# A change to a kernel

A Trainium2 kernel in Tile. Each change is traced through the code before it is run; then its result is given, and at the end why.

## The inputs

From the reference program:

~~~python
kernel_name = 'mk_gps_d2_gnn_r16_37ac4c'
~~~

The reference program's inputs, by name, type and shape:

~~~text
x: float32 [3125, 256]
src: int32 [103125]
dst: int32 [103125]
edge_type_8: int32 [103125]
L0_gnn_theta_w: float32 [256, 256]
L0_gnn_theta_b: float32 [256]
L0_gnn_phi_w: float32 [256, 256]
L0_gnn_phi_b: float32 [256]
L0_mix_W_qkv: float32 [256, 768]
L0_mix_b_qkv: float32 [768]
L0_mix_W_out: float32 [256, 256]
L0_mix_b_out: float32 [256]
L0_ffn_Wr: float32 [256, 8]
L0_ffn_br: float32 [8]
L0_ffn_W1: float32 [8, 256, 512]
L0_ffn_b1: float32 [8, 512]
L0_ffn_W2: float32 [8, 512, 256]
L0_ffn_b2: float32 [8, 256]
L0_ffn_gamma: float32 [256]
L0_ffn_beta: float32 [256]
L1_gnn_basis: float32 [4, 256, 256]
L1_gnn_comp: float32 [8, 4]
L1_gnn_loop_w: float32 [256, 256]
L1_gnn_h_bias: float32 [256]
L1_gnn_ln_gamma: float32 [256]
L1_gnn_ln_beta: float32 [256]
L1_mix_W_qkv: float32 [256, 384]
L1_mix_W_out: float32 [128, 256]
L1_mix_b_out: float32 [256]
L1_ffn_gamma: float32 [256]
L1_ffn_beta: float32 [256]
L1_ffn_Wr: float32 [256, 8]
L1_ffn_br: float32 [8]
L1_ffn_W1: float32 [8, 256, 512]
L1_ffn_b1: float32 [8, 512]
L1_ffn_W2: float32 [8, 512, 256]
L1_ffn_b2: float32 [8, 256]
~~~

## The kernel

This version passes the check below. Parts that the changes do not touch are left out, as marked.

~~~python
import math
from collections import deque
from contextlib import ExitStack
import concourse.bass as bass
import concourse.tile as tile
from concourse import mybir
from concourse.bass import ds
from concourse.masks import make_identity
from concourse._compat import with_exitstack
F32 = mybir.dt.float32
BF16 = mybir.dt.bfloat16
I32 = mybir.dt.int32
# ... lines 13 to 15 left out
PSUM = bass.MemoryType.PSUM
DRAM = bass.MemoryType.DRAM
P = 128
D = 256
# ... lines 20 to 28 left out
EPS = 1e-5
NX = 8
# ... lines 31 to 38 left out
GROUPS = tuple(range(a, b) for a, b in zip(CUTS, CUTS[1:]))
CUTS1 = (25, 22, 18, 14, 10, 6, 3, 1, 0)
GROUPS1 = tuple(range(b, a) for a, b in zip(CUTS1, CUTS1[1:]))
def rows(t):
    return LAST if t == NT - 1 else P
def chunks(n, most):
    k = -(-n // most)
    at = [n * i // k for i in range(k + 1)]
    return list(zip(at, at[1:]))
@with_exitstack
def gps_kernel(ctx: ExitStack, tc: tile.TileContext, a, out):
    nc = tc.nc
    V, S, G, PE = nc.vector, nc.scalar, nc.gpsimd, nc.tensor
    dram = ctx.enter_context(tc.tile_pool(name="dram", bufs=1, space=DRAM))
    keep = ctx.enter_context(tc.tile_pool(name="keep", bufs=1))
    small = ctx.enter_context(tc.tile_pool(name="small", bufs=6))
    work = ctx.enter_context(tc.tile_pool(name="work", bufs=2))
    ps_mm = ctx.enter_context(tc.tile_pool(name="ps_mm", bufs=4, space=PSUM))
    ps_tr = ctx.enter_context(tc.tile_pool(name="ps_tr", bufs=2, space=PSUM))
# ... lines 58 to 71 left out
    ident = keep.tile([P, P], F32, name="ident")
    make_identity(nc, ident)
    ones = keep.tile([P, P], F32, name="ones")
    V.memset(ones, 1.0)
    ones_row = ones[0:1, :]
# ... lines 77 to 86 left out
    before = keep.tile([P, NX, NX], F32, name="before")
    G.iota(before, pattern=[[1, NX], [-1, NX]], base=0, channel_multiplier=0, allow_small_or_imprecise_dtypes=True)
    V.tensor_scalar(before, before, 0.0, None, op0=ALU.is_gt)
# ... lines 90 to 95 left out
        S.dma_start(t, bass.AP(tensor=ap.tensor, offset=ap.offset, ap=[[0, P], [1, n]]))
# ... lines 97 to 104 left out
        V.bn_stats(out=st, in_=src)
        V.bn_aggr(out=mv, in_=st)
    def rstd(mv, rs):
        V.tensor_scalar(rs, mv[:, :, 1], EPS, None, op0=ALU.add)
        S.activation(rs, rs, AF.Sqrt)
        V.reciprocal(rs, rs)
    def normalize(dst, src, mv, rs):
        V.tensor_scalar(dst, src, mv[:, 0:1], rs, op0=ALU.subtract, op1=ALU.mult)
# ... lines 113 to 117 left out
    def to_xT(t, src):
        pt = ps_tr.tile([P, 2, P], F32, name="pt")
        for c in range(2):
            PE.transpose(pt[:, c, :], src[:, c * P : (c + 1) * P], ident)
        S.copy(xT[:, :, t * P : (t + 1) * P], pt)
    def tok_mm(ps, w, t, start=True, stop=True, lhs=None):
        lhs = xT if lhs is None else lhs
        for c in range(2):
            PE.matmul(
                ps, lhs[:, c, t * P : (t + 1) * P], w[:, c, :], start=start and c == 0, stop=stop and c == 1
            )
# ... lines 129 to 132 left out
    def top2(lg, nt, pool):
        gt = pool.tile([P, nt, NX, NX], F32, name="t2_gt")
# ... lines 135 to 138 left out
        V.tensor_tensor(gt, other, mine, op=ALU.is_gt)
        V.tensor_tensor(eq, other, mine, op=ALU.is_equal)
        V.tensor_tensor(eq, eq, before[:, None, :, :].to_broadcast(sh), op=ALU.mult)
        V.tensor_tensor(gt, gt, eq, op=ALU.add)
        rank = pool.tile([P, nt, NX], F32, name="t2_rank")
        V.reduce_sum(rank, gt, axis=AX.X)
        mx = pool.tile([P, nt, 1], F32, name="t2_mx")
        V.reduce_max(mx, lg, axis=AX.X)
        w = pool.tile([P, nt, NX], F32, name="t2_w")
        V.tensor_tensor(w, lg, mx.to_broadcast([P, nt, NX]), op=ALU.subtract)
        S.activation(w, w, AF.Exp)
        sel = pool.tile([P, nt, NX], F32, name="t2_sel")
        V.tensor_scalar(sel, rank, 1.5, None, op0=ALU.is_lt)
        V.tensor_tensor(w, w, sel, op=ALU.mult)
        sm = pool.tile([P, nt, 1], F32, name="t2_sum")
        V.reduce_sum(sm, w, axis=AX.X)
        V.reciprocal(sm, sm)
        V.tensor_tensor(w, w, sm.to_broadcast([P, nt, NX]), op=ALU.mult)
        return w, rank
    def softmax8(dst, src, pool):
        mx = pool.tile([P, 1], F32, name="s8_mx")
        V.reduce_max(mx, src, axis=AX.X)
        V.tensor_scalar(dst, src, mx, None, op0=ALU.subtract)
        sm = pool.tile([P, 1], F32, name="s8_sm")
        S.activation(dst, dst, AF.Exp, accum_out=sm)
        V.reciprocal(sm, sm)
        V.tensor_scalar(dst, dst, sm, None, op0=ALU.mult)
# ... lines 166 to 173 left out
    def general():
# ... lines 175 to 233 left out
            pc = ps_mm.tile([P, 512], F32, name="mm")
            PE.matmul(pc[:, :NT], upto, cnt, start=True, stop=True)
            ptot = ps_mm.tile([P, 512], F32, name="mm")
# ... lines 237 to 246 left out
        def sort_edges(dst_i):
# ... lines 248 to 251 left out
            with tc.tile_pool(name="srt", bufs=1) as sp:
                with tc.tile_pool(name="srt_h", bufs=1) as ep:
# ... lines 254 to 259 left out
                with tc.For_i(0, EPAD, P) as e0:
# ... lines 261 to 266 left out
                    pr = ps_tr.tile([P, 2, P], F32, name="pt")
                    PE.transpose(pr[:, 0, :], df.to_broadcast([P, P]), ident)
                    same = sp.tile([P, P], F32, name="same")
# ... lines 270 to 301 left out
                gt = gp.tile([P, GK, D], F32, name="gt")
# ... lines 303 to 313 left out
        def carry_over(last, ctl, op0, op1, neut):
            pt = ps_tr.tile([P, 2, P], F32, name="pt")
            for c in range(2):
                PE.transpose(pt[:, c, :], last[:, c * P : (c + 1) * P], ident)
# ... lines 318 to 320 left out
            pb = ps_tr.tile([P, 2, P], F32, name="pt")
            for c in range(2):
                PE.transpose(pb[:, c, :], sc[:, c, :], ident)
# ... lines 324 to 327 left out
        with ExitStack() as l0x:
# ... lines 329 to 340 left out
            with tc.tile_pool(name="e0", bufs=1) as e0p:
# ... lines 342 to 352 left out
                pl_ = ps_tr.tile([P, 2, P], F32, name="pt")
                PE.transpose(pl_[:, 0, :], dst_f[:, TE - 1 : TE].to_broadcast([P, P]), ident)
# ... lines 355 to 359 left out
                def node_index():
                    with tc.tile_pool(name="nix", bufs=1) as ep:
# ... lines 362 to 371 left out
                        for name, v in (("c_last", le), ("c_first", st)):
# ... lines 373 to 377 left out
                            chunk_of.append(r)
# ... lines 379 to 385 left out
                def mix_tile(t):
# ... lines 387 to 389 left out
                    pq = ps_mm.tile([P, 512], F32, name="mm")
                    tok_mm(pq, w_qkv[:, :, :512], t, stop=False)
                    PE.matmul(pq, ones_row, b_qkv[:, :512], start=False, stop=True)
                    pvv = ps_mm.tile([P, 512], F32, name="mm")
                    tok_mm(pvv[:, :D], w_qkv[:, :, 512:], t, stop=False)
                    PE.matmul(pvv[:, :D], ones_row, b_qkv[:, 512:], start=False, stop=True)
# ... lines 396 to 404 left out
                    V.reciprocal(ss, ss)
# ... lines 406 to 410 left out
                    S.activation(s4, s4, AF.Sqrt)
                    V.tensor_scalar(s4, s4, 1e-12, None, op0=ALU.max)
                    V.reciprocal(s4, s4)
                    V.tensor_tensor(s4, s4, ss[:, 0:1], op=ALU.mult)
                    V.tensor_scalar(q2, q2, s4, None, op0=ALU.mult)
                    pt = ps_tr.tile([P, 2, P], F32, name="pt")
                    for c in range(2):
                        PE.transpose(pt[:, c, :], q2[:, c * P : (c + 1) * P], ident)
# ... lines 419 to 432 left out
                        pw = ps_mm.tile([P, 512], F32, name="mm")
# ... lines 434 to 438 left out
                    pr = ps_mm.tile([P, 512], F32, name="mm")
# ... lines 440 to 442 left out
                def mix_end():
                    rn = m0.tile([P, D], F32, name="rn", bufs=1)
                    S.activation(rn, pnk[0], AF.Sqrt)
                    V.tensor_scalar(rn, rn, 1e-12, None, op0=ALU.max)
                    V.reciprocal(rn, rn)
# ... lines 448 to 453 left out
                        pu = ps_mm.tile([P, 512], F32, name="mm")
# ... lines 455 to 460 left out
                for t in range(NT):
                    fill.setdefault(1 + t, []).append(lambda t=t: mix_tile(t))
                fill.setdefault(30, []).append(node_index)
                with tc.tile_pool(name="m0", bufs=2) as m0, tc.tile_pool(name="gp0", bufs=2) as gp:
                    last = edge_pass(gp, btab[:], src_i, pen, ALU.min, ALU.max, fill)
                    carry_over(last, c_pen, ALU.min, ALU.max, 0)
            fin = l0x.enter_context(tc.tile_pool(name="fin0", bufs=3))
            pmean = ps_acc.tile([P, D], F32, name="pmean", tag="acc1")
            mv1 = gk.tile([P, NT, 2], F32, name="mv")
            rs1 = gk.tile([P, NT], F32, name="rs")
            for g in range(5):
                tiles = range(5 * g, 5 * g + 5)
                for t in tiles:
                    mg = fin.tile([P, D], F32, name="mg")
                    gather(mg, hist[:], idx_l[:, t : t + 1])
                    cg = fin.tile([P, D], F32, name="cg")
                    gather(cg, carry[:], idx_c[:, t : t + 1])
                    pa = ps_mm.tile([P, 512], F32, name="mm")
                    tok_mm(pa[:, :D], th_T, t, stop=False)
                    PE.matmul(pa[:, :D], ones_row, b_gnn, start=False, stop=True)
                    pm = ps_mm.tile([P, 512], F32, name="mm")
                    tok_mm(pm[:, :D], w_vo, t, stop=False)
                    for c in range(2):
                        PE.matmul(pm[:, :D], xt_q[:, t, c, :], u_mix[:, c, :], start=False, stop=False)
                    PE.matmul(pm[:, :D], ones_row, b_mix, start=False, stop=True)
                    V.scalar_tensor_tensor(mg, mg, pen_n[:, t : t + 1], cg, op0=ALU.min, op1=ALU.max)
                    V.tensor_tensor(mg, mg, pa[:, :D], op=ALU.add)
                    V.scalar_tensor_tensor(x[:, t, :], mg, 0.0, x[:, t, :], op0=ALU.max, op1=ALU.add)
# ... lines 489 to 491 left out
                rstd(mv1[:, s, :], rs1[:, s])
                for t in tiles:
                    normalize(xt_tok[:, t, :], x[:, t, :], mv1[:, t, :], rs1[:, t : t + 1])
# ... lines 495 to 497 left out
        with ExitStack() as f0x:
# ... lines 499 to 525 left out
            V.reciprocal(sc, sc)
# ... lines 527 to 580 left out
            rs2 = gk.tile([P, NT], F32, name="rs")
            for g in range(7):
# ... lines 583 to 585 left out
                for i in range(2):
                    for f in range(FC):
                        ph = ps_mm.tile([P, 512], F32, name="mm")
# ... lines 589 to 593 left out
                        S.activation(hT[:, i, f, :n], ph[:, :n], AF.Gelu, bias=b1[:, i, f : f + 1])
# ... lines 595 to 597 left out
                for j, t in enumerate(tiles):
                    py = ps_mm.tile([P, 512], F32, name="mm")
# ... lines 600 to 608 left out
                rstd(mvz[:, :k, :], rsz[:, :k])
                for j, t in enumerate(tiles):
                    normalize(z[:, j, :], z[:, j, :], mvz[:, j, :], rsz[:, j : j + 1])
# ... lines 612 to 616 left out
                rstd(mv2[:, s, :], rs2[:, s])
                for t in tiles:
                    xn = work.tile([P, D], F32, name="xn")
                    normalize(xn, x[:, t, :], mv2[:, t, :], rs2[:, t : t + 1])
                    to_xT(t, xn)
                    hs = f0m.tile([P, NX * D], F32, name="hs")
                    for b in range(4):
                        ph = ps_mm.tile([P, 512], F32, name="mm")
                        tok_mm(ph, w_rel[:, :, b * 512 : (b + 1) * 512], t)
                        evac(b, hs[:, b * 512 : (b + 1) * 512], ph)
                    nc.sync.dma_start(htab[t * P : (t + 1) * P, :], hs)
        with ExitStack() as l1x:
            l1w = l1x.enter_context(tc.tile_pool(name="l1w", bufs=1))
# ... lines 630 to 655 left out
                    pq = ps_mm.tile([P, 512], F32, name="mm")
# ... lines 657 to 662 left out
            def att_softmax():
# ... lines 664 to 666 left out
                V.reciprocal(ksum, ksum)
                V.tensor_scalar(ksum, ksum, 32.0**-0.5, None, op0=ALU.mult)
            def att_ctx(t):
                r = rows(t)
                pvv = ps_mm.tile([P, 512], F32, name="mm")
                tok_mm(pvv[:, :P], w1qkv[:, :, 2 * P :], t)
                vs = l1w.tile([P, P], F32, name="vs1", bufs=2)
                V.tensor_copy(vs, pvv[:, :P])
                pt = ps_tr.tile([P, 2, P], F32, name="pt")
                PE.transpose(pt[:r, 0, :], kT[:, t * P : t * P + r], ident)
# ... lines 677 to 682 left out
                pm = ps_mm.tile([P, 512], F32, name="mm")
# ... lines 684 to 686 left out
            for g in range(7):
                fill.setdefault(1 + g, []).append(lambda g=g: att_qk(g))
            fill.setdefault(8, []).append(att_softmax)
            for t in range(NT):
                fill.setdefault(9 + t, []).append(lambda t=t: att_ctx(t))
            fill.setdefault(9 + NT, []).append(att_end)
            with tc.tile_pool(name="gp1", bufs=2) as gp:
# ... lines 694 to 697 left out
            fin = l1x.enter_context(tc.tile_pool(name="fin1", bufs=3))
            wf = gk.tile([P, NT, NX], F32, name="wf")
            lg1 = fin.tile([P, NT, NX], F32, name="lg1", bufs=1)
            for g in range(5):
                tiles = range(5 * g, 5 * g + 5)
                hh = fin.tile([P, 5, D], F32, name="hh", bufs=2)
                mvh = [small.tile([P, 5, 2], F32, name=f"mvh{i}") for i in range(3)]
                rsh = [small.tile([P, 5], F32, name=f"rsh{i}") for i in range(3)]
                for j, t in enumerate(tiles):
                    mg = fin.tile([P, D], F32, name="mg")
                    gather(mg, hist[:], idx_l[:, t : t + 1])
                    cg = fin.tile([P, D], F32, name="cg")
                    gather(cg, carry[:], idx_c[:, t : t + 1])
                    pa = ps_mm.tile([P, 512], F32, name="mm")
                    tok_mm(pa[:, :D], w_loop, t, stop=False)
                    PE.matmul(pa[:, :D], ones_row, b_h, start=False, stop=True)
                    V.scalar_tensor_tensor(mg, mg, valid[:, t : t + 1], cg, op0=ALU.mult, op1=ALU.add)
                    V.tensor_tensor(mg, mg, pa[:, :D], op=ALU.add)
                    xn = work.tile([P, D], F32, name="xn")
                    normalize(xn, x[:, t, :], mv2[:, t, :], rs2[:, t : t + 1])
                    V.tensor_tensor(mg, mg, xn, op=ALU.add)
                    S.activation(hh[:, j, :], mg, AF.Gelu)
                    stats(hh[:, j, :], mvh[0][:, j, :])
                rstd(mvh[0], rsh[0])
                for j, t in enumerate(tiles):
                    h = hh[:, j, :]
                    pm = ps_mm.tile([P, 512], F32, name="mm")
                    PE.matmul(pm[:, :D], qT[:, t * P : (t + 1) * P], m_att, start=True, stop=False)
                    PE.matmul(pm[:, :D], ones_row, b1o, start=False, stop=True)
                    normalize(h, h, mvh[0][:, j, :], rsh[0][:, j : j + 1])
# ... lines 728 to 731 left out
                    stats(x[:, t, :], mvh[1][:, j, :])
                rstd(mvh[1], rsh[1])
                for j, t in enumerate(tiles):
                    h = hh[:, j, :]
                    normalize(h, x[:, t, :], mvh[1][:, j, :], rsh[1][:, j : j + 1])
                    stats(h, mvh[2][:, j, :])
                rstd(mvh[2], rsh[2])
                for j, t in enumerate(tiles):
                    h = hh[:, j, :]
                    normalize(h, h, mvh[2][:, j, :], rsh[2][:, j : j + 1])
# ... lines 742 to 744 left out
                    pl = ps_mm.tile([P, 512], F32, name="mm")
                    tok_mm(pl[:, :NX], wr1, t, stop=False)
                    PE.matmul(pl[:, :NX], ones_row, br1, start=False, stop=True)
                    V.tensor_copy(lg1[:, t, :], pl[:, :NX])
            with tc.tile_pool(name="t2", bufs=1) as t2p:
                w_full, _ = top2(lg1, NT, t2p)
                V.tensor_copy(wf, w_full)
        with tc.tile_pool(name="f1", bufs=2) as f1:
            b2a = f1.tile([NX, D], F32, name="b2a", bufs=1)
            nc.sync.dma_start(b2a, a["f1_b2"])
            for e in range(NX):
# ... lines 756 to 759 left out
                for g in range(7):
                    tiles = range(4 * g, min(4 * g + 4, NT))
                    n = len(tiles) * P
                    if e == 0:
                        for t in tiles:
                            pt = ps_tr.tile([P, 2, P], F32, name="pt")
                            PE.transpose(pt[:NX, 0, :], wf[:, t, :], ident)
                            wT = f1.tile([NX, P], F32, name="wT")
                            S.copy(wT, pt[:NX, 0, :])
                            pb = ps_mm.tile([P, 512], F32, name="mm")
# ... lines 770 to 772 left out
                    for f in range(FC):
                        ph = ps_mm.tile([P, 512], F32, name="mm")
# ... lines 775 to 779 left out
                        S.activation(hT[:, f, :n], ph[:, :n], AF.Gelu, bias=b1[:, f : f + 1])
                    for j, t in enumerate(tiles):
                        py = ps_mm.tile([P, 512], F32, name="mm")
# ... lines 783 to 804 left out
    with tc.tile_pool(name="pre", bufs=1) as pre, tc.tile_pool(name="bsp", bufs=2) as bsp:
# ... lines 806 to 808 left out
        with nc.allow_non_contiguous_dma(reason="the first destination of each block of edges"):
# ... lines 810 to 828 left out
        for j in range(7):
            pt = ps_tr.tile([P, 2, P], F32, name="pt")
            PE.transpose(pt[:, 0, :], blk_f[:, j : j + 1].to_broadcast([P, P]), ident)
# ... lines 832 to 854 left out
        V.tensor_copy(nxt_row[:, : P - 1], ident[:, 1:])
        nxt_col = pre.tile([P, P], F32, name="nxt_col")
        V.memset(nxt_col, 0.0)
        V.tensor_copy(nxt_col[:, P - 1 : P], ident[:, 0:1])
        pe_ = ps_mm.tile([P, 512], F32, name="mm")
# ... lines 860 to 863 left out
        V.scalar_tensor_tensor(idx2, src_i, float(NX), typ_i, op0=ALU.mult, op1=ALU.add)
# ... lines 865 to 869 left out
        V.tensor_scalar(real, dval, float(NN), None, op0=ALU.is_lt)
# ... lines 871 to 873 left out
        V.tensor_tensor(dg, dg, real, op=ALU.mult)
# ... lines 875 to 877 left out
        V.tensor_tensor(key, key, real, op=ALU.mult)
# ... lines 879 to 893 left out
            pc = ps_mm.tile([P, 512], F32, name="mm")
            PE.matmul(pc[:, : c1 - c0], ones_b, hot_1[:, c0:c1], start=True, stop=True)
            S.copy(all_[:, c0:c1], pc[:, : c1 - c0])
            pc = ps_mm.tile([P, 512], F32, name="mm")
# ... lines 898 to 903 left out
        V.tensor_tensor(cum, cum, all_, op=ALU.subtract)
        V.tensor_tensor(cum, cum, own, op=ALU.add)
        V.tensor_tensor(cum, cum, hot_1, op=ALU.mult)
# ... lines 907 to 912 left out
        V.tensor_scalar(r_hi, r_i, 7, None, op0=ALU.logical_shift_right)
# ... lines 914 to 924 left out
        for k, v in enumerate((st[:, :NT], dg, dval)):
            V.tensor_tensor(val[:, :, k, :], hi_oh, v[:, :, None].to_broadcast(sh), op=ALU.mult)
        pi = ps_mm.tile([P, 512], F32, name="mm")
# ... lines 928 to 943 left out
        V.tensor_tensor(room, deg, room, op=ALU.is_gt)
        V.reduce_sum(bad[:, 0:1], room, axis=AX.X)
        big = pre.tile([P, TE], F32, name="big")
        V.tensor_tensor(big, dst_i, nxt_i, op=ALU.is_gt)
        V.reduce_sum(bad[:, 1:2], big, axis=AX.X)
        pc = ps_mm.tile([P, 512], F32, name="mm")
# ... lines 950 to 955 left out
        V.tensor_tensor(w_b, w_b, th0, op=ALU.subtract)
        mv0 = keep.tile([P, NT, 2], F32, name="mv")
        rs0 = keep.tile([P, NT], F32, name="rs")
        for g in range(5):
# ... lines 960 to 962 left out
            rstd(mv0[:, s, :], rs0[:, s])
            bs = bsp.tile([P, 5, D], F32, name="bs")
            for t in range(5 * g, 5 * g + 5):
                xn = work.tile([P, D], F32, name="xn")
                normalize(xn, x[:, t, :], mv0[:, t, :], rs0[:, t : t + 1])
                to_xT(t, xn)
                pb = ps_mm.tile([P, 512], F32, name="mm")
                tok_mm(pb[:, :D], w_b, t)
# ... lines 971 to 975 left out
    def fast():
# ... lines 977 to 981 left out
        def edge_pass(gp, table, idx, op, bg, after, groups, most, pace):
            credit = 0.0
            for g, tiles in enumerate(groups):
                accs = []
                for t in tiles:
                    acc = accp.tile([P, D], F32, name="acc")
                    for i, (k0, k1) in enumerate(chunks(STEPS[t], most)):
                        m = k1 - k0
                        gt = gp.tile([P, most, D], F32, name="gt")
# ... lines 991 to 1001 left out
                        credit = min(credit, 0.0) + pace * (k1 - k0) if bg else 0.0
                        while bg and credit > 0.0:
                            cost, job = bg.popleft()
                            job()
                            credit -= cost
                    accs.append(acc)
                after(g, tiles, accs)
            while bg:
                bg.popleft()[1]()
# ... lines 1011 to 1015 left out
        with ExitStack() as l0x:
            l0w = l0x.enter_context(tc.tile_pool(name="l0w", bufs=1))
            idx1 = l0w.tile([P, NT, W], I32, name="idx1")
            with tc.tile_pool(name="raw", bufs=1) as rp:
# ... lines 1020 to 1043 left out
            def nodes_in(g):
                s = slice(5 * g, 5 * g + 5)
                mv = small.tile([P, 5, 2], F32, name="mv5")
                rs = small.tile([P, 5], F32, name="rs5")
# ... lines 1048 to 1050 left out
                rstd(mv, rs)
                for t in range(5 * g, 5 * g + 5):
                    xn = work.tile([P, D], F32, name="xn")
                    normalize(xn, x[:, t, :], mv[:, t - 5 * g, :], rs[:, t - 5 * g : t - 5 * g + 1])
# ... lines 1055 to 1057 left out
            def mix_tile(t):
# ... lines 1059 to 1061 left out
                pq = ps_mm.tile([P, 512], F32, name="mm")
                tok_mm(pq, w_qkv[:, :, :512], t, stop=False)
                PE.matmul(pq, ones_row, b_qkv[:, :512], start=False, stop=True)
                pvv = ps_mm.tile([P, 512], F32, name="mm")
                tok_mm(pvv[:, :D], w_qkv[:, :, 512:], t, stop=False)
                PE.matmul(pvv[:, :D], ones_row, b_qkv[:, 512:], start=False, stop=True)
# ... lines 1068 to 1076 left out
                V.reciprocal(ss, ss)
# ... lines 1078 to 1082 left out
                S.activation(s4, s4, AF.Sqrt)
                V.tensor_scalar(s4, s4, 1e-12, None, op0=ALU.max)
                V.reciprocal(s4, s4)
                V.tensor_tensor(s4, s4, ss[:, 0:1], op=ALU.mult)
                V.tensor_scalar(q2, q2, s4, None, op0=ALU.mult)
                pt = ps_tr.tile([P, 2, P], F32, name="pt")
                for c in range(2):
                    PE.transpose(pt[:, c, :], q2[:, c * P : (c + 1) * P], ident)
# ... lines 1091 to 1104 left out
                    pw = ps_mm.tile([P, 512], F32, name="mm")
# ... lines 1106 to 1110 left out
                pr = ps_mm.tile([P, 512], F32, name="mm")
# ... lines 1112 to 1114 left out
            def mix_end():
                rn = m0.tile([P, D], F32, name="rn", bufs=1)
                S.activation(rn, pnk[0], AF.Sqrt)
                V.tensor_scalar(rn, rn, 1e-12, None, op0=ALU.max)
                V.reciprocal(rn, rn)
# ... lines 1120 to 1125 left out
                    pu = ps_mm.tile([P, 512], F32, name="mm")
# ... lines 1127 to 1133 left out
            def fin0(tiles, accs):
# ... lines 1135 to 1137 left out
                for j, t in enumerate(tiles):
                    mg = accs[j]
                    pa = ps_mm.tile([P, 512], F32, name="mm")
                    tok_mm(pa[:, :D], th_T, t, stop=False)
                    PE.matmul(pa[:, :D], ones_row, b_gnn, start=False, stop=True)
                    pm = ps_mm.tile([P, 512], F32, name="mm")
                    tok_mm(pm[:, :D], w_vo, t, stop=False)
                    for c in range(2):
                        PE.matmul(pm[:, :D], xt_q[:, t, c, :], u_mix[:, c, :], start=False, stop=False)
                    PE.matmul(pm[:, :D], ones_row, b_mix, start=False, stop=True)
                    V.tensor_tensor(mg, mg, pa[:, :D], op=ALU.add)
                    V.scalar_tensor_tensor(x[:, t, :], mg, 0.0, x[:, t, :], op0=ALU.max, op1=ALU.add)
                    V.tensor_tensor(x[:, t, :], x[:, t, :], pm[:, :D], op=ALU.add)
                    stats(x[:, t, :], mv1[:, j, :])
                rstd(mv1[:, :k, :], rs1[:, :k])
                for j, t in enumerate(tiles):
                    if t == 0:
                        pmean[0] = ps_acc.tile([P, D], F32, name="pmean", tag="acc1")
                    normalize(xt_tok[:, t, :], x[:, t, :], mv1[:, j, :], rs1[:, j : j + 1])
# ... lines 1157 to 1159 left out
            bg = deque([(6.0, mix_weights)])
            for g in range(5):
                bg.append((18.0, lambda g=g: nodes_in(g)))
                for t in range(5 * g, 5 * g + 5):
                    bg.append((7.0, lambda t=t: mix_tile(t)))
            bg.append((6.0, mix_end))
            def after0(g, tiles, accs):
                bg.append((7.0 * len(tiles), lambda: fin0(tiles, accs)))
# ... lines 1168 to 1170 left out
            edge_pass(gp, btab[:], idx1, ALU.max, bg, after0, GROUPS, 8, 1.35)
        mv2 = keep.tile([P, NT, 2], F32, name="mv")
        rs2 = keep.tile([P, NT], F32, name="rs")
        with ExitStack() as f0x:
# ... lines 1175 to 1203 left out
            V.reciprocal(sc, sc)
# ... lines 1205 to 1257 left out
            def experts(tiles):
# ... lines 1259 to 1261 left out
                for i in range(2):
                    for f in range(FC):
                        ph = ps_mm.tile([P, 512], F32, name="mm")
# ... lines 1265 to 1269 left out
                        S.activation(hT[:, i, f, :n], ph[:, :n], AF.Gelu, bias=b1[:, i, f : f + 1])
                z = f0m.tile([P, 4, D], F32, name="z0")
                mvz = small.tile([P, 4, 2], F32, name="mvz")
                for j, t in enumerate(tiles):
                    py = ps_mm.tile([P, 512], F32, name="mm")
# ... lines 1275 to 1283 left out
            def tables(tiles, z, mvz):
                k = len(tiles)
                rsz = small.tile([P, 4], F32, name="rsz")
                rstd(mvz[:, :k, :], rsz[:, :k])
                for j, t in enumerate(tiles):
                    normalize(z[:, j, :], z[:, j, :], mvz[:, j, :], rsz[:, j : j + 1])
# ... lines 1290 to 1294 left out
                rstd(mv2[:, s, :], rs2[:, s])
                for t in tiles:
                    xn = work.tile([P, D], F32, name="xn")
                    normalize(xn, x[:, t, :], mv2[:, t, :], rs2[:, t : t + 1])
                    to_xT(t, xn)
                    hs = f0m.tile([P, NX * D], F32, name="hs")
                    for b in range(4):
                        ph = ps_mm.tile([P, 512], F32, name="mm")
                        tok_mm(ph, w_rel[:, :, b * 512 : (b + 1) * 512], t)
# ... lines 1304 to 1310 left out
            for i, tiles in enumerate(fours):
# ... lines 1312 to 1315 left out
        with ExitStack() as l1x:
            l1w = l1x.enter_context(tc.tile_pool(name="l1w", bufs=1))
            w_lu = l1w.tile([P, 2, 2 * D], F32, name="w_lu")
            nc.sync.dma_start(w_lu[:, :, :D], a["loop_w"].rearrange("(c p) n -> p c n", p=P))
            for c in range(2):
                d = w_lu[:, c, c * P : (c + 1) * P]
                V.tensor_tensor(d, d, ident, op=ALU.add)
            b_lu = l1w.tile([1, 2 * D], F32, name="b_lu")
            S.dma_start(b_lu[:, :D], a["h_bias"].rearrange("(o n) -> o n", o=1))
            S.dma_start(b_lu[:, D:], a["m1_bout"].rearrange("(o n) -> o n", o=1))
# ... lines 1326 to 1332 left out
            S.dma_start(br1, a["f1_br"].rearrange("(e o) -> e o", o=1))
            b2a = l1w.tile([NX, D], F32, name="b2a")
            S.dma_start(b2a, a["f1_b2"])
            b1 = l1w.tile([P, NX, FC], F32, name="b1")
            S.dma_start(b1, a["f1_b1"].rearrange("(e p) f -> p e f", p=P))
            wf = l1w.tile([P, NT, NX], F32, name="wf")
            gp = l1x.enter_context(tc.tile_pool(name="gp1", bufs=5))
            fin = l1x.enter_context(tc.tile_pool(name="fin1", bufs=1))
            f1 = l1x.enter_context(tc.tile_pool(name="f1", bufs=3))
            wp = l1x.enter_context(tc.tile_pool(name="wp", bufs=1))
            w1s, w2s = [None] * NX, [None] * NX
            def load_expert(e, pool):
                w1s[e] = mat_load(f"w1_{e}", a["f1_W1"][e], pool, F, nc.sync)
                w2s[e] = mat_load(f"w2_{e}", a["f1_W2"][e], pool, D, nc.sync)
            for e in range(5):
                load_expert(e, wp)
            kx = ExitStack()
            kp = kx.enter_context(tc.tile_pool(name="kp", bufs=1))
            w1qkv = mat_load("w1qkv", a["m1_qkv"], kp, 3 * P, nc.sync)
            w1o = kp.tile([P, D], F32, name="w1o")
            nc.sync.dma_start(w1o, a["m1_out"])
            bet1 = row_load("bet1", a["g1_beta"], D, kp)
            V.tensor_tensor(b_lu[:, D:], b_lu[:, D:], bet1, op=ALU.add)
            kT = kp.tile([P, NPAD], F32, name="kT")
            kmax = kp.tile([P, 1], F32, name="kmax")
            ksum = kp.tile([P, 1], F32, name="ksum")
            blocks = kp.tile([P, P], F32, name="blocks")
            V.memset(blocks, 0.0)
            for h in range(4):
                V.memset(blocks[32 * h : 32 * h + 32, 32 * h : 32 * h + 32], 1.0)
            pctx = ps_acc.tile([P, P], F32, name="pctx", tag="acc2")
            def att_k(g):
                n = min(512, NPAD - 512 * g)
                pq = ps_mm.tile([P, 512], F32, name="mm")
                for c in range(2):
                    PE.matmul(
                        pq[:, :n], w1qkv[:, c, P : 2 * P], xT[:, c, 512 * g : 512 * g + n],
                        start=(c == 0), stop=(c == 1),
                    )
                S.copy(kT[:, 512 * g : 512 * g + n], pq[:, :n])
            def att_softmax():
                V.reduce_max(kmax, kT[:, :NN], axis=AX.X)
                V.tensor_scalar(kmax, kmax, -1.0, None, op0=ALU.mult)
                S.activation(kT[:, :NN], kT[:, :NN], AF.Exp, bias=kmax, accum_out=ksum)
                V.reciprocal(ksum, ksum)
                V.tensor_scalar(ksum, ksum, 32.0**-0.5, None, op0=ALU.mult)
            def att_ctx(t):
                r = rows(t)
                pvv = ps_mm.tile([P, 512], F32, name="mm")
                tok_mm(pvv[:, :P], w1qkv[:, :, 2 * P :], t)
                vs = kp.tile([P, P], F32, name="vs1", bufs=2)
                S.copy(vs, pvv[:, :P])
                pt = ps_tr.tile([P, 2, P], F32, name="pt")
                PE.transpose(pt[:r, 0, :], kT[:, t * P : t * P + r], ident)
                ks = kp.tile([P, P], F32, name="ks1", bufs=2)
                S.copy(ks[:r, :], pt[:r, 0, :])
                PE.matmul(pctx, vs[:r, :], ks[:r, :], start=(t == 0), stop=(t == NT - 1))
            def att_end():
                cx = kp.tile([P, P], F32, name="cx")
                V.tensor_tensor(cx, pctx, blocks, op=ALU.mult)
                pm = ps_mm.tile([P, 512], F32, name="mm")
                PE.matmul(pm[:, :D], cx, w1o, start=True, stop=True)
                m_att = kp.tile([P, D], F32, name="m_att")
                V.tensor_scalar(m_att, pm[:, :D], ksum, None, op0=ALU.mult)
                pt = ps_tr.tile([P, 2, P], F32, name="pt")
                for c in range(2):
                    PE.transpose(pt[:, c, :], w1qkv[:, c, :P], ident)
                wqT = kp.tile([P, 2, P], F32, name="wqT")
                S.copy(wqT, pt)
                for c in range(2):
                    pu = ps_mm.tile([P, 512], F32, name="mm")
                    PE.matmul(pu[:, :D], wqT[:, c, :], m_att, start=True, stop=True)
                    V.tensor_copy(w_lu[:, c, D:], pu[:, :D])
                kx.close()
                wl = l1x.enter_context(tc.tile_pool(name="wl", bufs=1))
                for e in range(5, NX):
                    load_expert(e, wl)
            class Group:
                def __init__(self, tiles, accs):
                    self.tiles, self.accs = tiles, accs
# ... lines 1413 to 1436 stand in the diff
                        V.scalar_tensor_tensor(
# ... lines 1438 to 1455 stand in the diff
                        for j in range(k):
                            PE.transpose(pt[:, j * P : (j + 1) * P], self.hh[:, j, c * P : (c + 1) * P], ident)
                        S.activation(
                            xT[:, c, self.at0 : self.at0 + n], pt[:, :n], AF.Identity,
                            bias=betf[:, c : c + 1], scale=gamf[:, c : c + 1],
                        )
                    pl = ps_mm.tile([P, 512], F32, name="mm")
                    for c in range(2):
                        PE.matmul(
                            pl[:NX, :n], wr1[:, c, :], xT[:, c, self.at0 : self.at0 + n],
                            start=(c == 0), stop=(c == 1),
# ... lines 1467 to 1477 stand in the diff
                    pt = ps_tr.tile([P, 512], F32, name="pt")
                    for j, t in enumerate(self.tiles):
                        PE.transpose(pt[:NX, j * P : (j + 1) * P], wf[:, t, :], ident)
                    self.wT = fin.tile([NX, 4 * P], F32, name="wT")
                    S.copy(self.wT[:, : self.k * P], pt[:NX, : self.k * P])
                def hidden(self, e):
                    n, at0 = self.n, self.at0
                    hT = self.hT[e] = f1.tile([P, FC, 4 * P], F32, name="hT1")
                    for f in range(FC):
                        ph = ps_mm.tile([P, 512], F32, name="mm")
                        for c in range(2):
                            PE.matmul(
                                ph[:, :n], w1s[e][:, c, f * P : (f + 1) * P], xT[:, c, at0 : at0 + n],
                                start=(c == 0), stop=(c == 1),
                            )
                        S.activation(hT[:, f, :n], ph[:, :n], AF.Gelu, bias=b1[:, e, f : f + 1])
                    wb = self.wb[e] = ps_tr.tile([P, 512], F32, name="pt")
                    PE.matmul(
                        wb[:, :n], ident[:NX, e : e + 1].to_broadcast([NX, P]), self.wT[:, :n], start=True, stop=True
                    )
                def share(self, e):
                    n, hT = self.n, self.hT[e]
                    wb = self.wb.pop(e)
                    V.tensor_tensor(
                        hT[:, :, :n], hT[:, :, :n], wb[:, None, :n].to_broadcast([P, FC, n]), op=ALU.mult
                    )
                def outputs(self, e):
                    n, hT = self.n, self.hT.pop(e)
                    if e == 0:
                        self.py = [ps_acc.tile([P, 512], F32, name=f"py{c}", tag=f"acc{c + 1}") for c in range(2)]
                        for c in range(2):
                            PE.matmul(
                                self.py[c][:, :n], b2a[:, c * P : (c + 1) * P], self.wT[:, :n], start=True, stop=False
                            )
                    for c in range(2):
                        for f in range(FC):
                            PE.matmul(
# ... lines 1515 to 1531 stand in the diff
                        else:
                            for j, t in enumerate(two):
                                d = x[: rows(t), t, :]
                                V.tensor_tensor(d, d, pt[: rows(t), j * D : (j + 1) * D], op=ALU.add)
                def step(self, i):
                    if i < NX:
                        self.hidden(i)
                    if 1 <= i <= NX:
                        self.share(i - 1)
                    if i >= 2:
# ... lines 1542 to 1552 stand in the diff
                    scatter(out, id_i[:r, t : t + 1], x[:r, t, :])
            bg = deque()
            for g in range(7):
                bg.append((1.6, lambda g=g: att_k(g)))
            bg.append((6.0, att_softmax))
            for t in range(NT):
                bg.append((1.7, lambda t=t: att_ctx(t)))
            bg.append((6.0, att_end))
# ... lines 1561 to 1572 stand in the diff
                if len(done) > 3:
                    leave(done.popleft())
            with tc.manual_schedule(engines={mybir.EngineType.DVE, mybir.EngineType.Pool}):
                edge_pass(gp, htab.rearrange("n (r d) -> (n r) d", r=NX), idx2, ALU.add, bg, after1, GROUPS1, 4, 1.0)
                for tiles in done:
                    leave(tiles)
        fx.close()
    unfit = nc.values_load(flag[0:1, 0:1])
    with tc.If(unfit > 0) as branch:
        general()
    with branch.Else():
        fast()
def _layouts(i):
    import numpy as np
    def padded(v, n, fill):
        w = np.full((n, 1), fill, v.dtype)
        w[: len(v), 0] = v
        return w
    def cols(b):
        e = b.shape[0]
        return b.reshape(e, FC, P).transpose(0, 2, 1).reshape(e * P, FC)
    return {
        "x": i["x"],
        "dst": padded(i["dst"], EPAD + 1, NN),
        "src": padded(i["src"], EPAD, 0),
        "typ": padded(i["edge_type_8"], EPAD, 0),
        "th_T": i["L0_gnn_theta_w"].T,
        "th_b": i["L0_gnn_theta_b"],
        "ph_T": i["L0_gnn_phi_w"].T,
        "ph_b": i["L0_gnn_phi_b"],
        "m0_qkv": i["L0_mix_W_qkv"],
        "m0_bqkv": i["L0_mix_b_qkv"],
        "m0_vT": i["L0_mix_W_qkv"][:, 2 * D :].T,
        "m0_out": i["L0_mix_W_out"],
        "m0_bout": i["L0_mix_b_out"],
        "f0_WrT": i["L0_ffn_Wr"].T.reshape(-1),
        "f0_br": i["L0_ffn_br"],
        "f0_W1": i["L0_ffn_W1"].reshape(NX * D, F),
        "f0_b1": cols(i["L0_ffn_b1"]),
        "f0_W2": i["L0_ffn_W2"].reshape(NX * F, D),
        "f0_b2": i["L0_ffn_b2"],
        "f0_gamma": i["L0_ffn_gamma"],
        "f0_beta": i["L0_ffn_beta"],
        "basis": i["L1_gnn_basis"],
        "comp": i["L1_gnn_comp"].reshape(-1),
        "loop_w": i["L1_gnn_loop_w"],
        "h_bias": i["L1_gnn_h_bias"],
        "g1_gamma": i["L1_gnn_ln_gamma"],
        "g1_beta": i["L1_gnn_ln_beta"],
        "m1_qkv": i["L1_mix_W_qkv"],
        "m1_out": i["L1_mix_W_out"],
        "m1_bout": i["L1_mix_b_out"],
        "f1_gamma": i["L1_ffn_gamma"],
        "f1_beta": i["L1_ffn_beta"],
        "f1_Wr": i["L1_ffn_Wr"],
        "f1_br": i["L1_ffn_br"],
        "f1_W1": i["L1_ffn_W1"],
        "f1_b1": cols(i["L1_ffn_b1"]),
        "f1_W2": i["L1_ffn_W2"],
        "f1_b2": i["L1_ffn_b2"],
    }
def kernel(**inputs):
    import numpy as np
    import concourse.bacc as bacc
    from concourse.bass_utils import run_bass_kernel_spmd
    nc = bacc.Bacc("TRN2", target_bir_lowering=False, num_devices=1)
    arrays, args = {}, {}
    for name, v in _layouts({k: np.asarray(v) for k, v in inputs.items()}).items():
        v = np.ascontiguousarray(v)
        arrays[f"in_{name}_dram"] = v
        args[name] = nc.dram_tensor(
            f"in_{name}_dram", v.shape, mybir.dt.from_np(v.dtype), kind="ExternalInput"
        ).ap()
    out = nc.dram_tensor("out_0_dram", (NN, D), F32, kind="ExternalOutput").ap()
    with tile.TileContext(nc) as tc:
        gps_kernel(tc, args, out)
    r = run_bass_kernel_spmd(nc, [arrays], core_ids=[0])
    return r.results[0]["out_0_dram"]
~~~

## The check

Each version is built for the chip and then run in the instruction-level simulator with its race detector on. The run must end, and the outputs must be finite and agree with the reference within bounds. A version can fail by a data race, a semaphore race, a deadlock, NaN or inf, wrong values, a read of memory that it has not written, or a refusal by the build. The simulator fills memory that was never written with NaN and refuses most reads of bytes that still belong to an earlier tile. Tile gives a tile its slot at its first write; tiles of one tag take their slots in the order in which the code first writes them, while other ready work may be reordered; a deadlock over slots is found when the kernel is built. The race detector takes semaphore waits and drains, with what follows from them, as order. Queue order serves between TensorE's matmuls and transposes, except in the row-tile case below; on another engine it does not order a compute instruction's write after an earlier compute instruction's read, whatever the distance. It also counts as data races, when nothing orders them, two engines on one PSUM bank and 32-partition quadrant, reads included; two matmuls from different row tiles of one tiling mode into one bank and quadrant; and two Pool instructions in which different Q7 cores both read or both write the same 16 partitions, the cores being counted from each operand's start partition. A wait on an engine's compute instruction covers its earlier compute instructions. Most reads of SBUF or PSUM bytes last written under another tensor's name are refused, padding included.

## Change 1, to the kernel above

~~~diff
--- before.py
+++ after.py
@@ -1413,24 +1413,41 @@
                     self.k, self.s = len(tiles), slice(tiles[0], tiles[-1] + 1)
                     self.at0, self.n = tiles[0] * P, sum(rows(t) for t in tiles)
                     self.hT, self.wb = {}, {}
-                def sums(self):
-                    k = self.k
+                def loops(self, a, b):
+                    for j in range(a, min(b, self.k)):
+                        pa = self.pa[j] = ps_mm.tile([P, 512], F32, name="mm")
+                        tok_mm(pa, w_lu, self.tiles[j], stop=False)
+                        PE.matmul(pa, ones_row, b_lu, start=False, stop=True)
+                def gelus(self, a, b):
+                    for j in range(a, min(b, self.k)):
+                        t, mg, pa = self.tiles[j], self.accs[j], self.pa.pop(j)
+                        V.tensor_tensor(mg, mg, pa[:, :D], op=ALU.add)
+                        V.tensor_tensor(x[:, t, :], x[:, t, :], pa[:, D:], op=ALU.add)
+                        S.activation(self.hh[:, j, :], mg, AF.Gelu)
+                def sums_a(self):
                     self.hh = fin.tile([P, 4, D], F32, name="hh")
                     self.mvh = [small.tile([P, 4, 2], F32, name=f"mvh{i}") for i in range(2)]
                     self.rsh = [small.tile([P, 4], F32, name=f"rsh{i}") for i in range(3)]
-                    for j, t in enumerate(self.tiles):
-                        mg = self.accs[j]
-                        pa = ps_mm.tile([P, 512], F32, name="mm")
-                        tok_mm(pa, w_lu, t, stop=False)
-                        PE.matmul(pa, ones_row, b_lu, start=False, stop=True)
-                        V.tensor_tensor(mg, mg, pa[:, :D], op=ALU.add)
-                        V.tensor_tensor(x[:, t, :], x[:, t, :], pa[:, D:], op=ALU.add)
-                        S.activation(self.hh[:, j, :], mg, AF.Gelu)
+                    self.pa = {}
+                    self.loops(0, 2)
+                def sums_b(self):
+                    self.gelus(0, 2)
+                    self.loops(2, 4)
+                def sums_c(self):
+                    self.gelus(2, 4)
+                def root(self, rs):
+                    V.tensor_scalar(rs, rs, EPS, None, op0=ALU.add)
+                    S.activation(rs, rs, AF.Sqrt)
+                def states_a(self):
+                    k = self.k
                     for j in range(k):
                         stats(self.hh[:, j, :], self.mvh[0][:, j, :])
-                    rstd(self.mvh[0][:, :k, :], self.rsh[0][:, :k])
-                def states(self):
+                    rs = self.rsh[0][:, :k]
+                    V.tensor_copy(rs, self.mvh[0][:, :k, 1])
+                    self.root(rs)
+                def states_b(self):
                     k, mvh, rsh = self.k, self.mvh, self.rsh
+                    V.reciprocal(rsh[0][:, :k], rsh[0][:, :k])
                     for j, t in enumerate(self.tiles):
                         h = self.hh[:, j, :]
                         V.scalar_tensor_tensor(h, h, mvh[0][:, j, 0:1], gam1, op0=ALU.subtract, op1=ALU.mult)
@@ -1438,18 +1455,21 @@
                             x[:, t, :], h, rsh[0][:, j : j + 1], x[:, t, :], op0=ALU.mult, op1=ALU.add
                         )
                         stats(x[:, t, :], mvh[1][:, j, :])
-                    rs, var = rsh[1][:, :k], mvh[1][:, :k, 1]
-                    rstd(mvh[1][:, :k, :], rs)
-                    v2 = rsh[2][:, :k]
+                    V.tensor_copy(rsh[1][:, :k], mvh[1][:, :k, 1])
+                    self.root(rsh[1][:, :k])
+                def states_c(self):
+                    k, v2, rs = self.k, self.rsh[2][:, : self.k], self.rsh[1][:, : self.k]
+                    V.reciprocal(rs, rs)
                     V.tensor_tensor(v2, rs, rs, op=ALU.mult)
-                    V.tensor_tensor(v2, v2, var, op=ALU.mult)
-                    V.tensor_scalar(v2, v2, EPS, None, op0=ALU.add)
-                    S.activation(v2, v2, AF.Sqrt)
+                    V.tensor_tensor(v2, v2, self.mvh[1][:, :k, 1], op=ALU.mult)
+                    self.root(v2)
+                def states_d(self):
+                    k, v2, rs = self.k, self.rsh[2][:, : self.k], self.rsh[1][:, : self.k]
                     V.reciprocal(v2, v2)
                     V.tensor_tensor(rs, rs, v2, op=ALU.mult)
                     for j, t in enumerate(self.tiles):
-                        normalize(self.hh[:, j, :], x[:, t, :], mvh[1][:, j, :], rsh[1][:, j : j + 1])
-                def routes(self):
+                        normalize(self.hh[:, j, :], x[:, t, :], self.mvh[1][:, j, :], rs[:, j : j + 1])
+                def routes_a(self):
                     k, n = self.k, self.k * P
                     for c in range(2):
                         pt = ps_tr.tile([P, 512], F32, name="pt")
@@ -1467,11 +1487,13 @@
                         )
                     lgT = fin.tile([NX, 4 * P], F32, name="lgT")
                     S.activation(lgT[:, :n], pl[:NX, :n], AF.Identity, bias=br1)
-                    pt = ps_tr.tile([P, 512], F32, name="pt")
+                    self.pt = ps_tr.tile([P, 512], F32, name="pt")
                     for j in range(k):
-                        PE.transpose(pt[:, j * NX : (j + 1) * NX], lgT[:, j * P : (j + 1) * P], ident[:NX, :NX])
+                        PE.transpose(self.pt[:, j * NX : (j + 1) * NX], lgT[:, j * P : (j + 1) * P], ident[:NX, :NX])
+                def routes_b(self):
+                    k = self.k
                     lg1 = fin.tile([P, 4, NX], F32, name="lg1")
-                    V.tensor_copy(lg1[:, :k, :], pt[:, : k * NX].rearrange("p (j e) -> p j e", e=NX))
+                    V.tensor_copy(lg1[:, :k, :], self.pt[:, : k * NX].rearrange("p (j e) -> p j e", e=NX))
                     w_full, _ = top2(lg1[:, :k, :], k, fin)
                     V.tensor_copy(wf[:, self.s, :], w_full)
                 def shares(self):
@@ -1515,17 +1537,22 @@
                                 self.py[c][:, :n], w2s[e][:, f, c * P : (c + 1) * P], hT[:, f, :n],
                                 start=False, stop=(e == NX - 1 and f == FC - 1),
                             )
-                def end(self):
+                def end_a(self):
                     yT = fin.tile([P, 2, 4 * P], F32, name="yT")
                     for c in range(2):
                         S.copy(yT[:, c, : self.n], self.py[c][:, : self.n])
+                    self.back = []
                     for j0 in range(0, self.k, 2):
                         pt = ps_tr.tile([P, 512], F32, name="pt")
+                        self.back.append(pt)
                         two = self.tiles[j0 : j0 + 2]
                         for j, t in enumerate(two):
                             r, at = rows(t), (j0 + j) * P
                             for c in range(2):
                                 PE.transpose(pt[:r, j * D + c * P : j * D + (c + 1) * P], yT[:, c, at : at + r], ident)
+                def end_b(self):
+                    for j0, pt in zip(range(0, self.k, 2), self.back):
+                        two = self.tiles[j0 : j0 + 2]
                         if rows(two[-1]) == P:
                             d = x[:, two[0] : two[-1] + 1, :].rearrange("p t d -> p (t d)")
                             V.tensor_tensor(d, d, pt[:, : len(two) * D], op=ALU.add)
@@ -1542,11 +1569,14 @@
                         self.outputs(i - 2)
                 def jobs(self):
                     k = self.k
-                    first = [(2.0 * k, self.sums), (1.5 * k, self.states), (4.0, self.routes), (2.0, self.shares)]
+                    first = [
+                        (2.0, self.sums_a), (2.0, self.sums_b), (1.0, self.sums_c), (1.0, self.states_a),
+                        (1.0, self.states_b), (1.0, self.states_c), (1.0, self.states_d), (4.0, self.routes_a),
+                        (2.0, self.routes_b), (2.0, self.shares),
+                    ]
                     cost = [1.6, 1.6] + [3.1] * (NX - 2) + [1.6, 1.6]
                     rest = [(c * k, lambda i=i: self.step(i)) for i, c in enumerate(cost)]
-                    rest.append((1.0 * k, self.end))
-                    return first, rest
+                    return first, rest, [(1.0 * k, self.end_a), (0.5, self.end_b)]
             def leave(tiles):
                 for t in tiles:
                     r = rows(t)
@@ -1561,12 +1591,13 @@
             done = deque()
             late = []
             def after1(g, tiles, accs):
-                first, rest = Group(tiles, accs).jobs()
+                first, rest, end = Group(tiles, accs).jobs()
                 for i, job in enumerate(first):
                     bg.append(job)
-                    bg.extend(late[i : i + 1])
-                bg.extend(rest[:-4])
-                late[:] = rest[-4:]
+                    if late and i in (0, 2, 4, 6, 8):
+                        bg.append(late.pop(0))
+                bg.extend(rest[:-3])
+                late[:] = rest[-3:] + end
                 if g == len(GROUPS1) - 1:
                     bg.extend(late)
                 done.append(tiles)
~~~

### Trace

1. The diff, hunk by hunk.
 - `sums` becomes `loops`/`gelus` called from `sums_a`, `sums_b`, `sums_c`. The `ps_mm` tiles `pa` (tag "mm") are now kept in `self.pa` across jobs.
 - `states`, with the end of `sums`, becomes `states_a` to `states_d`. `rstd` is split into `V.tensor_copy`, `root` and a later `V.reciprocal`, over `rsh[0..2]` and `mvh[0..1]`.
 - `routes` becomes `routes_a` and `routes_b`, with `self.pt` (tag "pt", `ps_tr`) kept between them.
 - `end` becomes `end_a` and `end_b`. `self.back` keeps one `ps_tr` tile per pair of node tiles.
 - `jobs` returns ten `first` jobs, ten steps and two `end` jobs.
 - `after1` places the late jobs after `first` indices 0, 2, 4, 6 and 8, with `late[:] = rest[-3:] + end`.

2. The job order. `GROUPS1` from `CUTS1 = (25, 22, 18, 14, 10, 6, 3, 1, 0)` gives ranges 22–24, 18–21, 14–17, 10–13, 6–9, 3–5, 1–2 and 0, so k = 3, 4, 4, 4, 4, 3, 2, 1.
 `cost` has 2 + 6 + 2 = 10 entries, so `rest` is steps 0 to 9. Steps 0–6 go out at once, and `late` is steps 7, 8, 9, `end_a`, `end_b`.
 For g = 1 the queue receives: sums_a, step 7 of g = 0, sums_b, sums_c, step 8, states_a, states_b, step 9, states_c, states_d, end_a, routes_a, routes_b, end_b, shares.
 `bg.popleft()` takes jobs from the front, so credit changes only where in the edge pass a job falls, never the order among jobs.

3. `sums`: does holding `pa` exhaust the four "mm" slots? `sums_a` holds two. Step 7's `hidden(7)` then takes "mm" tiles `ph`, each freed by its `S.activation`, using the other two slots in turn. `sums_b` first reads both `pa` tiles in `gelus(0, 2)` and then writes two more; `sums_c` reads those. For k = 3, `min(b, self.k)` gives one tile in the second pair; for k = 1, `gelus(2, 4)` is empty. Nothing needed to free a slot stands behind a waiter, so tag "mm" holds up.

4. `states`: are values written before use? `V.tensor_copy(rs, self.mvh[0][:, :k, 1])` fills `rsh[0]`, `root` adds EPS and takes Sqrt, and `states_b` takes the reciprocal before `rsh[0][:, j : j + 1]` is read.
 `states_c` reciprocates `rsh[1]`, forms v2 = rs·rs·var, and `root(v2)` adds EPS and takes the root. `states_d` reciprocates v2, multiplies it into rs, and normalizes with rs. That is the removed arithmetic. In the old code `rs` was `rsh[1][:, :k]` as well, so the normalize operand is the same column.
 All operands are SBUF fp32, legal for VectorE and ScalarE.

5. The "pt" tag across steps: `hidden(i)` takes a `wb` tile, and `share(i - 1)` in the same step reads the previous one. Two slots suffice there: at step 7, wb[6] and wb[7] are live, and `share(6)` frees wb[6]. `share(7)` in step 8 frees wb[7]. No "pt" use lies between those steps, since sums_a, sums_b, sums_c and states_a write none. After step 8 both slots are free.

6. Now `end_a` for g = 0, k = 3. `range(0, 3, 2)` gives j0 = 0 and 2, so two tiles: `pt = ps_tr.tile([P, 512], F32, name="pt")`. Each is 512 × 4 = 2048 bytes, one whole bank. `ps_tr` has `bufs=2`. Both slots are therefore held after `end_a`.
 Their reader is in `end_b`: `V.tensor_tensor(d, d, pt[:, : len(two) * D], op=ALU.add)` or its per-tile form in the `else` branch. A tile's release depends on all its accessors, so neither slot comes free before that VectorE instruction.

7. Next in the queue is `routes_a` of g = 1. Its `for c in range(2)` loop does `pt = ps_tr.tile([P, 512], F32, name="pt")` and transposes `hh` into it, and later it takes a third "pt" tile, `self.pt`. The first of these writes needs a slot held by `self.back[0]`, and so needs `end_b`'s add.
 Can `end_b` run early? Its add is a VectorE instruction, and the edge pass runs under `tc.manual_schedule(engines={mybir.EngineType.DVE, mybir.EngineType.Pool})`, which by its name and arguments fixes VectorE to written order. In that order `routes_b` comes first: `V.tensor_copy(lg1[:, :k, :], self.pt[:, : k * NX].rearrange(...))`.

8. That copy reads `self.pt`, written by transposes of `lgT`. `lgT` comes from `pl`, a matmul over `xT`, which is filled from the very "pt" tiles waiting for a slot.
 The cycle is: routes_a transpose → slot of `back[0]` → `end_b` add → (VectorE order) `routes_b` copy → `self.pt` → routes_a. TensorE is not under manual order, but tiles of one tag are first written in code order, so routes_a's tiles cannot overtake `back`. ScalarE offers no exit either, for it does not read `back`.

9. Could a third "pt" bank exist? `ps_mm` uses four banks, `ps_tr` two, and the tags acc1 and acc2 of `ps_acc` are further accumulators: `py0` and `py1` are each [P, 512] fp32, a full bank. That makes the eight banks PSUM has. The line opening `ps_acc` is not printed, but `ps_tr` itself prints `bufs=2`.

10. Was the old order safe? The old `end` wrote each pt and added it within the same job, so each tile's reader stood ahead of any later pt's reader on VectorE. The old `routes` likewise ran as one job. The split removed that property.

11. Remaining places. `py` on acc1/acc2: `end_a` of g = 0 copies it well before g = 1's `outputs(0)`. `late` after the last group is appended in order and nothing follows it. `leave` waits for `len(done) > 3`. None of these comes before the cycle.

12. Weighing. The cycle is met at the second group on every schedule, needs no timing, and involves slots, so it should be found while the kernel is built. No data race, unwritten read or wrong arithmetic was found ahead of it. The one reservation is that the manual order's meaning is taken from its name and arguments. The forecast is a deadlock over the two "pt" slots.

Verdict before the run: it deadlocks (chance of passing: 5 in 100).

### Result

The version deadlocked.

~~~text
DeadlockException: Deadlock detected!
Tile pt_26102 (needed by I-26103, InstMatmult from kernel.py::1477) is waiting for a slot of tag 'pt' (without tag= or offset=, a tile's tag is its name) of pool 'ps_tr' (bufs=2); all of that tag's slots are held by pt_26078, pt_26083.
Tile gt_26323 (needed by I-26326, InstDMACopy from kernel.py::130) is waiting for a slot of tag 'gt' (without tag= or offset=, a tile's tag is its name) of pool 'gp1' (bufs=5); all of that tag's slots are held by gt_26165, gt_26207, gt_26223, gt_26259, gt_26307.
If the tiles on a line above must be live at the same time, raise bufs= for their tag or give some of them another tag.
  line 1678, in kernel: with tile.TileContext(nc) as tc:
~~~

## Trying a fix

Steps 6 to 8 already found this fault: `pt_26078` and `pt_26083` are the two `back` tiles of `end_a`, and `pt_26102` is the tile that `routes_a` wants. The `gt` line, five slots of `gp1`, likely only follows from stalled VectorE. A repair must put `end_b` ahead of `routes_a`.

~~~diff
--- before.py
+++ after.py
@@ -1595,5 +1595,5 @@
                 for i, job in enumerate(first):
                     bg.append(job)
-                    if late and i in (0, 2, 4, 6, 8):
+                    if late and i in (0, 2, 4, 5, 6):
                         bg.append(late.pop(0))
                 bg.extend(rest[:-3])
~~~

With `end_a` after `states_c` and `end_b` after `states_d`, only `states_d` lies between them, and it takes no "pt" tile. Both slots are then released by adds that stand before `routes_a` in VectorE order. Step 9 still precedes `end_a`, and all five late jobs keep their order. The remaining risk is a fault hidden by the deadlock, such as `leave` being written before a late add; `end_b` now comes sooner, which makes that less likely. Chance of passing: 88 in 100.

The patched version passed the check.

The build and the run confirm that the cycle is gone; the patched version was not run on a chip. The patch cures the fault for the check and keeps the split. `routes_a` and `routes_b` no longer stand between `end_a` and `end_b`; `states_d` does. "only `states_d` lies between them" counts jobs alone: instructions of the edge pass may also fall there, and lines 991 to 1001 of it are left out, so for them the pass is the evidence. "must put `end_b` ahead of `routes_a`" is too strong: both `end` jobs could also stand between `routes_b` and `shares`.

## Why change 1 failed

The rule comes from the code and the message: where VectorE is kept in written order and every slot of a tag is held until a VectorE instruction frees it, no VectorE instruction written before the first of those may depend on a further tile of that tag. Before the change, `end` wrote and added each `pt` within one job, which protected these lines; the split of `routes` is no part of the fault, for an unsplit `routes` between `end_a` and `end_b` would still have its copy of the third `pt` ahead of `end_b`'s add in VectorE order.

On a chip. The build stops while the instructions are being ordered, so no program exists and nothing reaches a chip.

The trace in hindsight. The forecast was right, by the right cause. Steps 6 to 8 decided it and hold.

Step 7 took the meaning of `manual_schedule` from its name and arguments; the deadlock, and the pass of the patched version with `end_b` ahead of `routes_a`, bear it out. Step 9 rested on the unprinted opening of `ps_acc`, but the message's "bufs=2" settles the slot count. The message does not give the group, so the second group of step 12 remains likely.

To carry over. When a job is split so that tiles stay live between its halves, list every job placed between the halves and count the slots of the same tag that the live tiles leave free. A job that needs more must not feed an instruction written before the second half's reader, in the order kept on that reader's engine. `sums_a` and `sums_b` with step 7 between them pass, since two "mm" slots stay free.
